# A change to a kernel

A Trainium2 kernel in Tile. Each change is traced through the code before it is run; then its result is given, and at the end why.

## The inputs

The reference program's inputs, by name, type and shape:

~~~text
x: float32 [4, 192, 128, 128]
L0_conv_w_qkv: float32 [768, 192, 1, 1]
L0_conv_w_dw: float32 [768, 1, 3, 3]
L0_conv_w_proj: float32 [192, 192, 1, 1]
L0_conv_w_fc1: float32 [12, 192, 1, 1]
L0_conv_b_fc1: float32 [12]
L0_conv_w_fc2: float32 [192, 12, 1, 1]
L0_conv_b_fc2: float32 [192]
L0_conv_temperature: float32 [8, 1, 1]
L1_conv_pos_w: float32 [192, 1, 3, 3]
L1_conv_pos_b: float32 [192]
L1_conv_qkv_w: float32 [576, 192]
L1_conv_proj_w: float32 [192, 192]
~~~

## The kernel

This version passes the check below. Parts that the changes do not touch are left out, as marked.

~~~python
from contextlib import ExitStack
import concourse.bass as bass
import concourse.tile as tile
from concourse import mybir
from concourse._compat import with_exitstack
F32 = mybir.dt.float32
BF16 = mybir.dt.bfloat16
AF = mybir.ActivationFunctionType
ALU = mybir.AluOpType
AX = mybir.AxisListType
B, C, H, W = 4, 192, 128, 128
HEADS0 = 8
CH0 = C // HEADS0
RED = 12
NPX = H * W
HALF = 96
G = 64
NG = 3
RB = 4
# ... lines 20 to 25 stand in the diff
GT = NT * 4
QR = 28
def segments(row, n=RB):
    out, done = [], 0
    while done < n:
        slot = (row + done) % RING
        length = min(n - done, RING - slot)
        out.append((slot, length, done))
        done += length
    return out
def dwconv_taps(nc, out, ring, w, row, start):
    slot = row % RING
    start(out, ring[:, slot : slot + RB, 1 : W + 1])
    for t in range(NT):
        if t == 4:
            continue
        dy, dx = t // 3 - 1, t % 3
        for slot, n, o in segments(row + dy):
            nc.vector.scalar_tensor_tensor(
                out[:, o : o + n, :],
                ring[:, slot : slot + n, dx : dx + W],
                w[:, t : t + 1],
                out[:, o : o + n, :],
                ALU.mult,
                ALU.add,
            )
def rows3(t):
    return t.rearrange("p (r w) -> p r w", w=W)
@with_exitstack
def channel_attention_then_dilated_attention(ctx: ExitStack, tc: tile.TileContext, d, out: bass.AP):
    nc = tc.nc
    x = d["x"]
    const = ctx.enter_context(tc.tile_pool(name="const", bufs=1))
    dram = ctx.enter_context(tc.tile_pool(name="dram", bufs=1, space=bass.MemoryType.DRAM))
    def load(pool, name):
# ... lines 61 to 78 stand in the diff
        wts = ctx.enter_context(tc.tile_pool(name="p1w", bufs=1))
        rings = ctx.enter_context(tc.tile_pool(name="p1r", bufs=1))
        xs_p = ctx.enter_context(tc.tile_pool(name="p1x", bufs=4))
        u_p = ctx.enter_context(tc.tile_pool(name="p1u", bufs=4))
        v_p = ctx.enter_context(tc.tile_pool(name="p1v", bufs=6))
        junk_p = ctx.enter_context(tc.tile_pool(name="p1j", bufs=2))
        st = ctx.enter_context(tc.tile_pool(name="p1s", bufs=2))
        ps_u = ctx.enter_context(tc.tile_pool(name="p1pu", bufs=6, space=bass.MemoryType.PSUM))
        ps_g = ctx.enter_context(tc.tile_pool(name="p1pg", bufs=2, space=bass.MemoryType.PSUM))
        wx, wx2, dwv = load(wts, "wx"), load(wts, "wx2"), load(wts, "dwv")
        wl, wl2, dwl = load(wts, "wl"), load(wts, "wl2"), load(wts, "dwl")
        wprojI, wprojT = load(wts, "eye"), load(wts, "wprojT")
        fc1T, bfc1, fc2T, bfc2 = (load(wts, n) for n in ("fc1T", "bfc1", "fc2T", "bfc2"))
        nc.vector.tensor_add(wprojI, wprojI, wprojT)
        ring = rings.tile([128, 3, RING, W + 2], F32, tag="ring", name="ring")
        nc.gpsimd.memset(ring, 0.0)
        for p in range(B // 2):
            im0 = 2 * p
            xsum = st.tile([128, 3, NB], F32, tag="xsum", name=f"xsum{p}")
            xcol = st.tile([128, 3, 2, H], F32, tag="xcol", name=f"xcol{p}")
            xrow = st.tile([128, 3, 3], F32, tag="xrow", name=f"xrow{p}")
            nc.gpsimd.memset(xrow, 0.0)
            if p:
                nc.gpsimd.memset(ring[:, :, RING - 1, :], 0.0)
            for i in range(NB + 1):
                if i < NB:
                    rows = slice(i * RB, (i + 1) * RB)
                    xt = xs_p.tile([128, 3, PX], F32, tag="xt", name=f"xt{p}_{i}")
                    nc.sync.dma_start(
                        xt[:, 0:2, :], x[im0 : im0 + 2, 0:128, rows, :].rearrange("b c h w -> c b (h w)")
                    )
                    for im in range(2):
                        nc.sync.dma_start(
                            xt[im * G : (im + 1) * G, 2, :], x[im0 + im, 128:C, rows, :].rearrange("c h w -> c (h w)")
                        )
                    slot = i * RB % RING
                    us = [u_p.tile([128, 3, PX], F32, tag="us", name=f"us{p}_{i}_{im}") for im in range(2)]
                    for mt in range(3):
                        cols = slice(mt * 128, (mt + 1) * 128)
                        pus = [ps_u.tile([128, PX], F32, tag="pu", name=f"pu{p}_{i}_{mt}_{im}") for im in range(2)]
                        for im in range(2):
                            nc.tensor.matmul(pus[im], wx[:, cols], xt[:, im, :], start=True, stop=False)
                        for im in range(2):
                            half = slice(im * G, (im + 1) * G)
                            nc.tensor.matmul(pus[im], wx2[half, cols], xt[half, 2, :], start=False, stop=True)
                        for im in range(2):
                            nc.scalar.copy(us[im][:, mt, :], pus[im])
                    for im in range(2):
# ... lines 127 to 132 left out
                    for im in range(2):
                        half = slice(im * G, (im + 1) * G)
# ... lines 135 to 137 left out
                    for im in range(2):
                        half = slice(im * G, (im + 1) * G)
                        nc.tensor.matmul(pus[2][half], wx[:, 2 * C + 128 :], xt[:, im, :], start=True, stop=False)
                    for im in range(2):
                        half = slice(im * G, (im + 1) * G)
# ... lines 143 to 163 left out
                for k in range(3):
                    dwconv_taps(
# ... lines 166 to 170 left out
                        lambda o, a, k=k: nc.scalar.activation(o, a, AF.Copy, scale=dwv[:, k, 4:5]),
                    )
                rows = slice(j * RB, (j + 1) * RB)
                nc.sync.dma_start(
                    v_dram[im0 : im0 + 2, 0:128, rows, :].rearrange("b c h w -> c b (h w)"), vts[:, 0:2, :]
                )
                for im in range(2):
                    nc.sync.dma_start(
                        v_dram[im0 + im, 128:C, rows, :].rearrange("c h w -> c (h w)"), vts[im * G : (im + 1) * G, 2, :]
                    )
            gate_bias(nc, st, ps_g, p, xsum, xcol, xrow, wl, wl2, dwl, fc1T, bfc1, fc2T, bfc2, wprojI, biases[p])
def gate_bias(nc, st, ps_g, p, xsum, xcol, xrow, wl, wl2, dwl, fc1T, bfc1, fc2T, bfc2, wprojI, bias):
    small = lambda shape, name: st.tile(shape, F32, tag=name, name=f"{name}{p}")
    tot = small([128, 3], "tot")
    nc.vector.reduce_sum(tot, xsum, axis=AX.X)
    col = small([128, 3, 2], "col")
    nc.vector.reduce_sum(col, xcol, axis=AX.X)
    reach = small([128, 3, 3, 3], "reach")
    cut = small([128, 3, 3, 2], "cut")
    nc.vector.tensor_sub(reach[:, :, :, 1], tot.unsqueeze(2).to_broadcast([128, 3, 3]), xrow)
    for e, c in enumerate((1, 0)):
        nc.vector.tensor_copy(cut[:, :, :, e], col[:, :, c : c + 1].to_broadcast([128, 3, 3]))
        nc.vector.tensor_sub(cut[:, :, 0, e], cut[:, :, 0, e], xcol[:, :, c, H - 1])
# ... lines 194 to 196 left out
    lt = small([HALF, 2, 2, NT], "lt")
    for im in range(2):
        half = slice(im * G, (im + 1) * G)
        pl = ps_g.tile([HALF, 2, NT], F32, tag="pg", name=f"pl{p}_{im}")
        for m in range(2):
            cols = slice(m * HALF, (m + 1) * HALF)
            nc.tensor.matmul(pl[:, m, :], wl[:, cols], taps(reach[:, im]), start=True, stop=False)
            nc.tensor.matmul(pl[:, m, :], wl2[half, cols], taps(reach[half, 2]), start=False, stop=True)
        nc.vector.tensor_mul(lt[:, :, im, :], pl, dwl)
    pool = small([HALF, 2, 2], "pool")
    nc.vector.reduce_sum(pool, lt, axis=AX.X)
    nc.vector.tensor_scalar_mul(pool, pool, 1.0 / NPX)
    pf = ps_g.tile([RED, 2], F32, tag="pg", name=f"pf{p}")
    for s in range(2):
        nc.tensor.matmul(pf, fc1T[:, s, :], pool[:, s, :], start=s == 0, stop=s == 1)
    hid = small([RED, 2], "hid")
    nc.vector.tensor_scalar(hid, pf, bfc1, 0.0, ALU.add, ALU.max)
    pf2 = ps_g.tile([HALF, 2, 2], F32, tag="pg", name=f"pf2{p}")
    for m in range(2):
        nc.tensor.matmul(pf2[:, m, :], fc2T[:, m * HALF : (m + 1) * HALF], hid, start=True, stop=True)
    gate, sig = small([HALF, 2, 2], "gate"), small([HALF, 2, 2], "sig")
    nc.vector.tensor_add(gate, pf2, bfc2.unsqueeze(2).to_broadcast([HALF, 2, 2]))
    nc.scalar.activation(sig, gate, AF.Sigmoid)
# ... lines 220 to 241 stand in the diff
        fin = ctx.enter_context(tc.tile_pool(name="paf", bufs=1))
        ps_c = ctx.enter_context(tc.tile_pool(name="papc", bufs=4, space=bass.MemoryType.PSUM))
        ps_g = ctx.enter_context(tc.tile_pool(name="papg", bufs=2, space=bass.MemoryType.PSUM))
        ps_s = ctx.enter_context(tc.tile_pool(name="paps", bufs=2, space=bass.MemoryType.PSUM))
        same, fold, ones = load(wts, "same"), load(wts, "fold"), load(wts, "ones")
        wph, tempr = load(wts, "wph"), load(wts, "temp")
        logits = fin.tile([CH0, B, HEADS0, CH0], F32, tag="logits", name="logits")
        nq = fin.tile([CH0, B, HEADS0], F32, tag="nq", name="nq")
        nk = fin.tile([CH0, B, HEADS0, CH0], F32, tag="nk", name="nk")
        def convolved(hd, which, pool):
            c0 = which * C + hd * CH0
            full = pool.tile([128, B, W, CH0], F32, tag="conv", name=f"conv{which}_{hd}")
            stats = st.tile([128, B, CH0, 6], F32, tag=f"stats{which}", name=f"stats{which}_{hd}")
            for c4 in range(0, CH0, 4):
                band = band_p.tile([128, 4, 3, 128], F32, tag="band", name=f"band{which}_{hd}_{c4}")
                nc.sync.dma_start(band, d["bands"][:, c0 + c4 : c0 + c4 + 4])
                u = u_p.tile([128, 4, B, W], F32, tag="u", name=f"u{which}_{hd}_{c4}")
                for b in range(B):
                    nc.sync.dma_start(
                        u[:, :, b, :], qk_dram[b, c0 + c4 : c0 + c4 + 4].rearrange("c h w -> h c w")
                    )
                for c in range(4):
                    pc = ps_c.tile([128, B, W], F32, tag="pc", name=f"pc{which}_{hd}_{c4}_{c}")
                    nc.tensor.matmul(pc, band[:, c, 1, :], u[:, c], start=True, stop=False)
                    nc.tensor.matmul(
                        pc[:, :, 1:W], band[:, c, 0, :], u[:, c, :, 0 : W - 1], start=False, stop=False
                    )
                    nc.tensor.matmul(
                        pc[:, :, 0 : W - 1], band[:, c, 2, :], u[:, c, :, 1:W], start=False, stop=True
                    )
                    nc.scalar.copy(full[:, :, :, c4 + c], pc)
                    for b in range(B):
                        nc.vector.bn_stats(stats[:, b, c4 + c, :], pc[:, b, :])
            flat = stats.rearrange("p b c s -> p (b c) s")
            sq = st.tile([128, B, CH0], F32, tag=f"sq{which}", name=f"sq{which}_{hd}")
# ... lines 277 to 279 left out
            nc.vector.tensor_scalar_mul(sqf, sqf, float(W // 2))
# ... lines 281 to 283 left out
        def products(hd, q, sq, k, sk):
            gram = ps_g.tile([HALF, B, HALF], F32, tag="gram", name=f"gram{hd}")
            for b in range(B):
                for w in range(0, W, 4):
                    four = lambda a: a[:, b, w : w + 4, :].rearrange("p w c -> p (w c)")
                    nc.tensor.matmul(gram[:, b, :], four(q), four(k), start=w == 0, stop=w + 4 == W)
            kept = st.tile([HALF, B, CH0, 4], F32, tag="kept", name=f"kept{hd}")
            nc.vector.tensor_mul(
                kept,
                gram.rearrange("p b (w c) -> p b c w", w=4),
                same.unsqueeze(1).unsqueeze(1).to_broadcast([HALF, B, CH0, 4]),
            )
            part = st.tile([HALF, B * CH0], F32, tag="part", name=f"part{hd}")
            nc.vector.reduce_sum(part, kept.rearrange("p b c w -> p (b c) w"), axis=AX.X)
            sm = ps_s.tile([CH0, 2 * B * CH0 + B], F32, tag="sm", name=f"sm{hd}")
            nc.tensor.matmul(sm[:, : B * CH0], fold, part, start=True, stop=True)
            nc.tensor.matmul(
                sm[:, B * CH0 : 2 * B * CH0], ones[:, :CH0], sk.rearrange("p b c -> p (b c)"), start=True, stop=True
            )
            for b in range(B):
                nc.tensor.matmul(
                    sm[:, 2 * B * CH0 + b : 2 * B * CH0 + b + 1], sq[:, b, :], ones[:, :1], start=True, stop=True
                )
            by_image = lambda a: a.rearrange("p (b c) -> p b c", b=B)
            nc.vector.tensor_copy(logits[:, :, hd, :], by_image(sm[:, : B * CH0]))
            nc.vector.tensor_copy(nk[:, :, hd, :], by_image(sm[:, B * CH0 : 2 * B * CH0]))
            nc.vector.tensor_copy(nq[:, :, hd], sm[:, 2 * B * CH0 :])
# ... lines 311 to 314 left out
        for n in (nq, nk):
            flat = n.rearrange("p b h -> p (b h)") if n is nq else n.rearrange("p b h c -> p (b h c)")
            nc.scalar.activation(flat, flat, AF.Sqrt)
            nc.vector.tensor_scalar_max(flat, flat, 1e-12)
            nc.vector.reciprocal(flat, flat)
        nc.vector.tensor_mul(nq, nq, tempr.unsqueeze(1).to_broadcast([CH0, B, HEADS0]))
        nh = B * HEADS0
        rows = logits.rearrange("p b h c -> p (b h) c")
        wide = lambda a: a.unsqueeze(2).to_broadcast([CH0, nh, CH0])
        nc.vector.tensor_mul(rows, rows, nk.rearrange("p b h c -> p (b h) c"))
        nc.vector.tensor_mul(rows, rows, wide(nq.rearrange("p b h -> p (b h)")))
        top, tot = fin.tile([CH0, nh], F32, tag="top", name="top"), fin.tile([CH0, nh], F32, tag="tot", name="tot")
        nc.vector.tensor_reduce(top, rows, AX.X, ALU.max)
        nc.vector.tensor_sub(rows, rows, wide(top))
        nc.scalar.activation(rows, rows, AF.Exp)
        nc.vector.reduce_sum(tot, rows, axis=AX.X)
        nc.vector.reciprocal(tot, tot)
        nc.vector.tensor_mul(rows, rows, wide(tot))
        for b in range(B):
            mixed = fin.tile([CH0, HEADS0, C], F32, tag="mixed", bufs=2, name=f"mixed{b}")
            for hd in range(0, HEADS0, 2):
                pm = ps_c.tile([128, B, W], F32, tag="pc", name=f"pm{b}_{hd}")
                two = pm.rearrange("p b w -> p (b w)")[:CH0, : 2 * C].rearrange("p (h o) -> p h o", h=2)
                for e in range(2):
# ... lines 339 to 551 stand in the diff
    eye = np.eye(C, dtype=f).reshape(2, HALF, C).transpose(1, 0, 2)
    pick = np.zeros((128, QR + 32), f)
    pick[np.arange(128), QR + np.arange(128) // HD1] = 1
    order = np.zeros((128, NS), f)
    for col in range(NS):
        order[col // 4 % 4 * 32 + col // 16 * 4 + col % 4, col] = 1
    spread = np.zeros((3, NT, 4, NT, 4, HD1), f)
    for t in range(NT):
        for h in range(4):
            spread[:, t, h, t, h] = 1
    import ml_dtypes
    bf = ml_dtypes.bfloat16
    return {
        "same": np.repeat(np.eye(4, dtype=f), CH0, axis=0),
        "fold": np.tile(np.eye(CH0, dtype=f), (4, 1)),
        "ones": np.ones((128, CH0), f),
        "eye": eye,
        "pick": pick,
        "order": order,
        "spread": spread.reshape(NS, NT, 128).astype(bf),
        "ident16": np.eye(128, dtype=f).astype(bf),
    }
def _laid_out(inputs):
    import numpy as np
    a = {k: np.asarray(v) for k, v in inputs.items()}
    wq = a["L0_conv_w_qkv"][:, :, 0, 0]
    dw = a["L0_conv_w_dw"][:, 0].reshape(4 * C, NT)
    wproj = a["L0_conv_w_proj"][:, :, 0, 0]
    w1 = a["L1_conv_qkv_w"]
    def halves(w):
        return w.reshape(2, HALF, -1).transpose(1, 0, 2)
# ... lines 583 to 595 stand in the diff
        return np.stack([w[:128], w[:128], rest(w)], axis=1)
    bands = np.zeros((H, 2 * C, 3, H), dw.dtype)
    taps = dw[: 2 * C].reshape(2 * C, 3, 3)
    for dy in range(3):
        o = np.arange(max(0, 1 - dy), min(H, H + 1 - dy))
        bands[o + dy - 1, :, :, o] = taps[:, dy, :]
    wx = wq[: 3 * C].T
    out = {
        "x": a["x"],
        "wx": wx[:128],
        "wx2": rest(wx),
        "bands": bands,
        "wl": wq[3 * C :].T[:128],
        "wl2": rest(wq[3 * C :].T),
        "dwl": halves(dw[3 * C :]),
        "wprojT": halves(wproj.T),
        "fc1T": halves(a["L0_conv_w_fc1"][:, :, 0, 0].T),
        "bfc1": a["L0_conv_b_fc1"].reshape(RED, 1),
        "fc2T": a["L0_conv_w_fc2"][:, :, 0, 0].T,
        "bfc2": a["L0_conv_b_fc2"].reshape(2, HALF).T,
# ... lines 616 to 626 stand in the diff
def build(arrays):
    import concourse.bacc as bacc
    nc = bacc.Bacc("TRN2", target_bir_lowering=False, num_devices=1)
    d = {
        n: nc.dram_tensor(f"in_{n}", a.shape, mybir.dt.from_np(a.dtype), kind="ExternalInput").ap()
        for n, a in arrays.items()
    }
    out = nc.dram_tensor("out_0", (B, C, H, W), F32, kind="ExternalOutput").ap()
    with tile.TileContext(nc) as tc:
        channel_attention_then_dilated_attention(tc, d, out)
    return nc
def kernel(**inputs):
    from concourse.bass_utils import run_bass_kernel_spmd
    arrays = _laid_out(inputs)
    nc = build(arrays)
    r = run_bass_kernel_spmd(nc, [{f"in_{n}": v for n, v in arrays.items()}], core_ids=[0])
    return r.results[0]["out_0"]
~~~

## The check

Each version is built for the chip and then run in the instruction-level simulator with its race detector on. The run must end, and the outputs must be finite and agree with the reference within bounds. A version can fail by a data race, a semaphore race, a deadlock, NaN or inf, wrong values, a read of memory that it has not written, or a refusal by the build. The simulator fills memory that was never written with NaN and refuses most reads of bytes that still belong to an earlier tile. Tile gives a tile its slot at its first write; tiles of one tag take their slots in the order in which the code first writes them, while other ready work may be reordered; a deadlock over slots is found when the kernel is built.

## Change 1, to the kernel above

~~~diff
--- before.py
+++ after.py
@@ -20,6 +20,7 @@
 NB = H // RB
 PX = RB * W
 RING = 12
+RING_K, RING_V = 16, 20
 NT = 9
 HD1 = 32
 NS = NG * NT * 4
@@ -61,18 +62,20 @@
         t = pool.tile(list(d[name].shape), d[name].dtype, tag=name, name=name)
         nc.sync.dma_start(t, d[name])
         return t
-    mixes, biases = [], []
+    wp1 = load(const, "wp1")
+    mix1, mix2, biases = [], [], []
+    for b in range(B):
+        mix1.append(const.tile([128, C], F32, tag=f"mix1{b}", name=f"mix1{b}"))
+        mix2.append(const.tile([128, C], F32, tag=f"mix2{b}", name=f"mix2{b}"))
+        nc.sync.dma_start(mix2[b][0:G], d["wp2"])
     for p in range(B // 2):
-        mix = const.tile([128, NG, NG, 128], F32, tag=f"mix{p}", name=f"mix{p}")
-        nc.gpsimd.memset(mix, 0.0)
-        mixes.append(mix)
         biases.append(const.tile([128, NG], F32, tag=f"bias{p}", name=f"bias{p}"))
     qk_dram = dram.tile([B, 2 * C, H, W], F32, tag="qk_dram", name="qk_dram")
     v_dram = dram.tile([B, C, H, W], F32, tag="v_dram", name="v_dram")
     mix_dram = dram.tile([B, C, C], F32, tag="mix_dram", name="mix_dram")
     project(tc, d, x, load, qk_dram, v_dram, biases)
-    channel_attention(tc, d, load, qk_dram, mix_dram, mixes)
-    second_pass(tc, d, x, load, mixes, biases, v_dram, out)
+    channel_attention(tc, d, load, qk_dram, mix_dram, mix1, mix2)
+    second_pass(tc, d, x, load, wp1, mix1, mix2, biases, v_dram, out)
 def project(tc, d, x, load, qk_dram, v_dram, biases):
     nc = tc.nc
     with ExitStack() as ctx:
@@ -220,22 +223,17 @@
     nc.vector.tensor_mul(gate, gate, sig)
     pb = ps_g.tile([128, NG], F32, tag="pg", name=f"pb{p}")
     for im in range(2):
-        for m in range(NG):
+        half = slice(im * G, (im + 1) * G)
+        for to, cols in ((pb[:, im : im + 1], slice(0, 128)), (pb[half, 2:3], slice(128, C))):
             for s in range(2):
-                nc.tensor.matmul(
-                    pb[im * G : (im + 1) * G, m : m + 1],
-                    wprojI[:, s, m * G : (m + 1) * G],
-                    gate[:, s, im : im + 1],
-                    start=s == 0,
-                    stop=s == 1,
-                )
+                nc.tensor.matmul(to, wprojI[:, s, cols], gate[:, s, im : im + 1], start=s == 0, stop=s == 1)
     nc.vector.tensor_copy(bias, pb)
-def channel_attention(tc, d, load, qk_dram, mix_dram, mixes):
+def channel_attention(tc, d, load, qk_dram, mix_dram, mix1, mix2):
     nc = tc.nc
     with ExitStack() as ctx:
         wts = ctx.enter_context(tc.tile_pool(name="paw", bufs=1))
         band_p = ctx.enter_context(tc.tile_pool(name="pab", bufs=4))
-        u_p = ctx.enter_context(tc.tile_pool(name="pau", bufs=4))
+        u_p = ctx.enter_context(tc.tile_pool(name="pau", bufs=3))
         q_p = ctx.enter_context(tc.tile_pool(name="paq", bufs=1))
         k_p = ctx.enter_context(tc.tile_pool(name="pak", bufs=1))
         st = ctx.enter_context(tc.tile_pool(name="pas", bufs=2))
@@ -339,213 +337,286 @@
                     nc.tensor.matmul(two[:, e, :], logits[:, b, hd + e, :], wph[:, hd + e, :], start=True, stop=True)
                 nc.vector.tensor_copy(mixed[:, hd : hd + 2, :], two)
             nc.sync.dma_start(mix_dram[b].rearrange("(h c) o -> c h o", c=CH0), mixed)
-            p0 = (b % 2) * G
-            for k in range(NG):
-                nc.sync.dma_start(
-                    mixes[b // 2][p0 : p0 + G, k, :, p0 : p0 + G],
-                    mix_dram[b, k * G : (k + 1) * G, :].rearrange("c (m o) -> c m o", o=G),
-                )
-def second_pass(tc, d, x, load, mixes, biases, v_dram, out):
+            nc.sync.dma_start(mix1[b], mix_dram[b, 0:128, :])
+            nc.sync.dma_start(mix2[b][G:128], mix_dram[b, 128:C, :])
+def second_pass(tc, d, x, load, wp1, mix1, mix2, biases, v_dram, out):
     nc = tc.nc
     with ExitStack() as ctx:
-        wts = ctx.enter_context(tc.tile_pool(name="p2w", bufs=1))
-        rings = ctx.enter_context(tc.tile_pool(name="p2r", bufs=1))
-        xp = ctx.enter_context(tc.tile_pool(name="p2x", bufs=3))
-        w4 = ctx.enter_context(tc.tile_pool(name="p2a", bufs=4))
-        w3 = ctx.enter_context(tc.tile_pool(name="p2b", bufs=3))
-        w2 = ctx.enter_context(tc.tile_pool(name="p2c", bufs=2))
-        w1 = ctx.enter_context(tc.tile_pool(name="p2d", bufs=1))
-        ps_c = ctx.enter_context(tc.tile_pool(name="p2pc", bufs=2, space=bass.MemoryType.PSUM))
-        ps_e = ctx.enter_context(tc.tile_pool(name="p2pe", bufs=3, space=bass.MemoryType.PSUM))
-        ps_s = ctx.enter_context(tc.tile_pool(name="p2ps", bufs=1, space=bass.MemoryType.PSUM))
-        wp, wqkv, wo = (load(wts, n) for n in ("wp", "wqkv", "wo"))
-        posw, posb = (load(wts, n) for n in ("posw", "posb"))
+        pool = lambda name, bufs, **kw: ctx.enter_context(tc.tile_pool(name=name, bufs=bufs, **kw))
+        wts, rings = pool("p2w", 1), pool("p2r", 1)
+        in_p, y_p, w5, w4, w3, w2, w1 = (
+            pool(f"p2{c}", n) for c, n in (("x", 2), ("y", 4), ("a", 5), ("b", 4), ("c", 3), ("d", 2), ("e", 1))
+        )
+        psum = lambda name, bufs: pool(name, bufs, space=bass.MemoryType.PSUM)
+        ps_c, ps_e, ps_q, ps_y, ps_s, ps_t = (
+            psum(f"p2p{c}", n) for c, n in (("c", 2), ("e", 2), ("q", 1), ("y", 1), ("s", 1), ("t", 1))
+        )
+        wq1, wq2, wo, posw, posb = (load(wts, n) for n in ("wq1", "wq2", "wo", "posw", "posb"))
         pick, order, spread, ident16 = (load(wts, n) for n in ("pick", "order", "spread", "ident16"))
         nc.vector.tensor_scalar_add(posw[:, :, 4], posw[:, :, 4], 1.0)
-        hring = rings.tile([128, NG, RING, W + 2], F32, tag="hring", name="hring")
-        kring = rings.tile([128, NG, RING, W + 6], F32, tag="kring", name="kring")
-        vring = rings.tile([128, NG, RING, W + 6], F32, tag="vring", name="vring")
+        hring = rings.tile([128, 3, RING, W + 2], F32, tag="hring", name="hring")
+        kring = rings.tile([128, NG, RING_K, W + 6], F32, tag="kring", name="kring")
+        vring = rings.tile([128, NG, RING_V, W + 6], F32, tag="vring", name="vring")
         nc.gpsimd.memset(hring, 0.0)
-        def mm3(ps, w, m, rhs, start=True, stop=True):
-            for k in range(NG):
-                nc.tensor.matmul(ps, w[:, k, m, :], rhs[k], start=start and k == 0, stop=stop and k == NG - 1)
-        for p in range(B // 2):
-            mix, bias = mixes[p], biases[p]
-            qs = {}
-            if p:
-                nc.gpsimd.memset(hring[:, :, RING - 1, :], 0.0)
-            def layer0(i):
-                xt = xp.tile([128, NG, PX], F32, tag="xt", name=f"x{p}_{i}")
-                vt = xp.tile([128, NG, PX], F32, tag="vt", name=f"v{p}_{i}")
-                for t, of in ((xt, x), (vt, v_dram)):
-                    for im in range(2):
-                        nc.sync.dma_start(
-                            t[im * G : (im + 1) * G],
-                            of[2 * p + im, :, i * RB : (i + 1) * RB, :].rearrange("(g c) h w -> c g (h w)", c=G),
-                        )
-                xt, vs = ([t[:, k, :] for k in range(NG)] for t in (xt, vt))
-                slot = i * RB % RING
-                for m in range(NG):
-                    pc = ps_c.tile([128, PX], F32, tag="pc", name=f"ph{p}_{i}_{m}")
-                    mm3(pc, wp, m, xt, stop=False)
-                    mm3(pc, mix, m, vs, start=False)
+        mm = nc.tensor.matmul
+        work, tiles = [], {}
+        halves2 = [slice(0, G), slice(G, 128)]
+        def at(t, f, *args):
+            work.append((t, len(work), f, args))
+        def runs(n, dy, size, reflect):
+            p, i = divmod(n, NB)
+            out = []
+            for o in range(RB):
+                r = i * RB + o + dy
+                if not 0 <= r < H:
+                    if not reflect:
+                        continue
+                    r = -r if r < 0 else 2 * (H - 1) - r
+                slot = (p * H + r) % size
+                if out and out[-1][0] + out[-1][1] == slot and out[-1][2] + out[-1][1] == o:
+                    out[-1][1] += 1
+                else:
+                    out.append([slot, 1, o])
+            return out
+        def loads(n):
+            p, i = divmod(n, NB)
+            rows = slice(i * RB, (i + 1) * RB)
+            t = tiles["in", n] = in_p.tile([128, 6, PX], F32, tag="in", name=f"in{n}")
+            for e, of in enumerate((x, v_dram)):
+                of = of[2 * p : 2 * p + 2, :, rows, :]
+                nc.sync.dma_start(t[:, 2 * e : 2 * e + 2, :], of[:, 0:128].rearrange("b c h w -> c b (h w)"))
+                nc.sync.dma_start(t[halves2[e], 4:6, :], of[:, 128:C].rearrange("b c h w -> c b (h w)"))
+        def plan_h(n):
+            p, i = divmod(n, NB)
+            slot = n * RB % RING
+            def product(m, j):
+                if j == 0:
+                    tiles["ph", n, m] = ps_c.tile([128, PX], F32, tag="pc", name=f"ph{n}_{m}")
+                ps, t = tiles["ph", n, m], tiles["in", n]
+                for im in range(2):
+                    if m < 2 and m != im:
+                        continue
+                    w = (wp1, mix1[2 * p + im], mix2[2 * p + im])[j]
+                    to, cols = (ps, slice(0, 128)) if m < 2 else (ps[halves2[im]], slice(128, C))
+                    mm(to, w[:, cols], t[:, 2 * j + im, :], start=j == 0, stop=j == 2)
+                if j == 2:
                     nc.scalar.activation(
-                        hring[:, m, slot : slot + RB, 1 : W + 1], rows3(pc), AF.Identity, bias=bias[:, m : m + 1]
-                    )
-                if i == NB - 1:
-                    nc.gpsimd.memset(hring[:, :, H % RING, :], 0.0)
-            def position(i):
-                ys = []
+                        hring[:, m, slot : slot + RB, 1 : W + 1],
+                        rows3(tiles.pop(("ph", n, m))),
+                        AF.Identity,
+                        bias=biases[p][:, m : m + 1],
+                    )
+            for m in range(3):
+                for j in range(3):
+                    at(n + 0.6 + 0.4 * (3 * m + j) / 9, product, m, j)
+        def plan_conv(n):
+            slot = n * RB % RING
+            def centre(k):
+                if k == 0:
+                    tiles["y", n] = y_p.tile([128, 3, PX], F32, tag="y", name=f"y{n}")
+                acc = tiles["pa", n, k] = ps_y.tile([128, PX], F32, tag="pa", name=f"pa{n}_{k}")
+                nc.scalar.activation(
+                    rows3(acc),
+                    hring[:, k, slot : slot + RB, 1 : W + 1],
+                    AF.Identity,
+                    bias=posb[:, k : k + 1],
+                    scale=posw[:, k, 4:5],
+                )
+            def tap(k, t, last):
+                acc = rows3(tiles["pa", n, k])
+                to = rows3(tiles["y", n][:, k, :]) if last else acc
+                for slot, length, o in runs(n, t // 3 - 1, RING, False):
+                    nc.vector.scalar_tensor_tensor(
+                        to[:, o : o + length, :],
+                        hring[:, k, slot : slot + length, t % 3 : t % 3 + W],
+                        posw[:, k, t : t + 1],
+                        acc[:, o : o + length, :],
+                        ALU.mult,
+                        ALU.add,
+                    )
+            for k in range(3):
+                at(n + 2 + (8 * k + 0.2) / 24, centre, k)
+                for j, t in enumerate((0, 1, 2, 6, 7, 8, 3, 5)):
+                    at(n + 2 + (8 * k + j + 0.9) / 24, tap, k, t, j == 7)
+        def project(to, n, col, j):
+            y = tiles["y", n]
+            for im in range(2):
+                half = halves2[im]
+                if j == 0:
+                    mm(to[half], wq1[:, col : col + G], y[:, im, :], start=True, stop=False)
+                else:
+                    mm(to[half], wq2[half, col : col + G], y[half, 2, :], start=False, stop=True)
+        def plan_kv(n):
+            def product(which, g, j):
+                if j == 0:
+                    tiles["pkv", n, which, g] = ps_c.tile([128, PX], F32, tag="pc", name=f"pkv{n}_{which}_{g}")
+                ps = tiles["pkv", n, which, g]
+                project(ps, n, which * C + g * G, j)
+                if j == 0:
+                    return
+                del tiles["pkv", n, which, g]
+                ring, size = (kring, RING_K) if which == 1 else (vring, RING_V)
+                slot, pad = n * RB % size, g + 1
+                rows = ring[:, g, slot : slot + RB, :]
+                nc.scalar.copy(rows[:, :, 3 : 3 + W], rows3(ps))
+                nc.gpsimd.tensor_copy(rows[:, :, 3 - pad : 3], rows[:, :, 3 + pad : 3 : -1])
+                nc.gpsimd.tensor_copy(rows[:, :, 3 + W : 3 + W + pad], rows[:, :, W + 1 : W + 1 - pad : -1])
+            for which in (1, 2):
                 for g in range(NG):
-                    y = w4.tile([128, PX], F32, tag="y", name=f"y{p}_{i}_{g}")
-                    dwconv_taps(
-                        nc,
-                        rows3(y),
-                        hring[:, g],
-                        posw[:, g, :],
-                        i * RB,
-                        lambda o, a, g=g: nc.scalar.activation(
-                            o, a, AF.Identity, bias=posb[:, g : g + 1], scale=posw[:, g, 4:5]
-                        ),
-                    )
-                    ys.append(y)
-                return ys
-            def qkv(i, ys):
-                slot = i * RB % RING
-                q = w2.tile([128, NG, PX], F32, tag="q", name=f"q{p}_{i}")
-                qs[i] = q
+                    for j in range(2):
+                        at(n + 3 + 0.42 * (6 * (which - 1) + 2 * g + j) / 12, product, which, g, j)
+        def windows(ring, size, n, g, t):
+            dil = g + 1
+            dy, dx = (t // 3 - 1) * dil, (t % 3 - 1) * dil
+            for slot, length, o in runs(n, dy, size, True):
+                yield ring[:, g, slot : slot + length, 3 + dx : 3 + dx + W], slice(o * W, (o + length) * W)
+        def plan_scores(n):
+            t0 = n + 4.65
+            def query(g):
+                q = tiles["q", n, g] = ps_q.tile([128, PX], F32, tag="q", name=f"q{n}_{g}")
+                for j in range(2):
+                    project(q, n, g * G, j)
+            def prod(g, t):
+                q = tiles["q", n, g]
+                to = tiles["prod", n, g, t] = w3.tile([128, PX], F32, tag="prod", name=f"prod{n}_{g}_{t}")
+                for win, px in windows(kring, RING_K, n, g, t):
+                    nc.vector.tensor_mul(rows3(to[:, px]), rows3(q[:, px]), win)
+            def pick_sums(g, t):
+                k = g * NT + t
+                row, quad = divmod(k, 4)
+                if k == 0:
+                    tiles["sc", n] = ps_s.tile([128, PX], F32, tag="sc", name=f"sc{n}")
+                mm(
+                    tiles["sc", n][quad * 32 : (quad + 1) * 32, :],
+                    pick[:, QR - 4 * row : QR - 4 * row + 32],
+                    tiles.pop(("prod", n, g, t)),
+                    start=row == 0,
+                    stop=k + 4 >= NG * NT,
+                )
+            for g in range(NG):
+                at(t0 + (NT * g + 0.1) / 27, query, g)
+                for t in range(NT):
+                    at(t0 + (NT * g + t + 0.5) / 27, prod, g, t)
+                    at(t0 + (NT * g + t + 2.0) / 27, pick_sums, g, t)
+        def plan_softmax(n):
+            t0 = n + 5.65
+            nh = RB * NG
+            by_tap = lambda a: a.rearrange("p r (g t f) -> p (r g) t f", t=NT, f=4)
+            over = lambda a: a.rearrange("p r (g t f) -> p (r g) f t", t=NT, f=4)
+            wide = lambda a: a.unsqueeze(2).to_broadcast([128, nh, NT, 4])
+            whole = lambda a: a.rearrange("p r (g c) -> p (r g) c", c=GT)
+            part = lambda s: tiles["parts", n][:, :, :, s, :].rearrange("p r g c -> p (r g) c")
+            def reorder():
+                s_sb = w1.tile([128, PX], F32, tag="s_sb", name=f"s{n}")
+                nc.scalar.copy(s_sb, tiles.pop(("sc", n)))
+                st = tiles["st", n] = ps_t.tile([128, RB, NS], F32, tag="st", name=f"st{n}")
+                for r in range(RB):
+                    mm(st[:, r, :], s_sb[:, r * W : (r + 1) * W], order, start=True, stop=True)
+            def top():
+                mx = tiles["mx", n] = w2.tile([128, nh, 4], F32, tag="mx", name=f"mx{n}")
+                nc.vector.tensor_reduce(mx, over(tiles["st", n]), AX.X, ALU.max)
+            def below():
+                e = tiles["e", n] = w2.tile([128, RB, NS], F32, tag="e", name=f"e{n}")
+                nc.vector.tensor_sub(by_tap(e), by_tap(tiles.pop(("st", n))), wide(tiles.pop(("mx", n))))
+                nc.scalar.activation(e, e, AF.Exp, scale=HD1**-0.5)
+            def total():
+                sm = tiles["sm", n] = w2.tile([128, nh, 4], F32, tag="sm", name=f"sm{n}")
+                nc.vector.reduce_sum(sm, over(tiles["e", n]), axis=AX.X)
+                nc.vector.reciprocal(sm, sm)
+            def divide():
+                e = tiles["e", n]
+                nc.gpsimd.tensor_mul(by_tap(e), by_tap(e), wide(tiles.pop(("sm", n))))
+            def part0():
+                tiles["parts", n] = w2.tile([128, RB, NG, 3, GT], BF16, tag="parts", name=f"parts{n}")
+                nc.scalar.copy(part(0), whole(tiles["e", n]))
+            def rest():
+                e = whole(tiles["e", n])
+                nc.gpsimd.tensor_sub(e, e, part(0))
+            def part1():
+                nc.scalar.copy(part(1), whole(tiles["e", n]))
+            def part2():
+                nc.gpsimd.tensor_sub(part(2), whole(tiles.pop(("e", n))), part(1))
+            def transposed(g):
+                parts = tiles["parts", n]
+                pe = ps_t.tile([128, RB, NS], F32, tag="st", name=f"pe{n}_{g}").bitcast(BF16)
+                pe = pe.rearrange("p r c -> p (r c)")[:NS, :PX]
+                for r in range(RB):
+                    nc.tensor.transpose(
+                        pe[:, r * W : (r + 1) * W], parts[:, r, g].rearrange("p s c -> p (s c)"), ident16
+                    )
+                e_sb = tiles["e_sb", n, g] = w2.tile([NS, PX], BF16, tag=f"e_sb{g}", name=f"e_sb{n}_{g}")
+                nc.scalar.copy(e_sb, pe)
+            for t, f in (
+                (0.045, reorder),
+                (0.07, top),
+                (0.09, below),
+                (0.14, total),
+                (0.16, divide),
+                (0.19, part0),
+                (0.21, rest),
+                (0.24, part1),
+                (0.26, part2),
+            ):
+                at(t0 + t, f)
+            for g in range(NG):
+                at(t0 + 0.31 + 0.04 * g, transposed, g)
+        def plan_mixed(n):
+            p, i = divmod(n, NB)
+            t0 = n + 6.1
+            def expand(g, t):
+                ex = tiles["ex", n, g, t] = ps_e.tile([128, PX], F32, tag="ex", name=f"ex{n}_{g}_{t}")
+                mm(ex, spread[:, t, :], tiles["e_sb", n, g], start=True, stop=True)
+            def term(g, t):
+                ex = tiles.pop(("ex", n, g, t))
+                if t == 0:
+                    to = tiles["acc", n, g] = w5.tile([128, PX], F32, tag="acc", name=f"acc{n}_{g}")
+                else:
+                    to = w4.tile([128, PX], F32, tag="term", name=f"term{n}_{g}_{t}")
+                for win, px in windows(vring, RING_V, n, g, t):
+                    nc.vector.tensor_mul(rows3(to[:, px]), rows3(ex[:, px]), win)
+                if t:
+                    acc = tiles["acc", n, g]
+                    nc.gpsimd.tensor_add(acc, acc, to)
+            def outputs(m, g):
+                if m == 0 and g == 0:
+                    tiles["o", n] = w2.tile([128, 3, PX], F32, tag="o", name=f"o{n}")
+                if g == 0:
+                    tiles["po", n, m] = [
+                        ps_c.tile([128, PX], F32, tag="pc", name=f"po{n}_{m}_{e}") for e in range(2 - m)
+                    ]
+                ps, acc, o = tiles["po", n, m], tiles["acc", n, g], tiles["o", n]
+                for im in range(2):
+                    half = halves2[im]
+                    to, cols = (ps[0][half], slice(128, C)) if m else (ps[im], slice(0, 128))
+                    mm(to, wo[half, g, cols], acc[half], start=g == 0, stop=g == NG - 1)
+                if g < NG - 1:
+                    return
+                rows = slice(i * RB, (i + 1) * RB)
+                for e in range(2 - m):
+                    nc.scalar.copy(o[:, 2 * m + e, :], ps[e])
+                if m == 0:
+                    nc.sync.dma_start(
+                        out[2 * p : 2 * p + 2, 0:128, rows, :].rearrange("b c h w -> c b (h w)"), o[:, 0:2, :]
+                    )
+                    return
+                for im in range(2):
+                    nc.sync.dma_start(
+                        out[2 * p + im, 128:C, rows, :].rearrange("c h w -> c (h w)"), o[halves2[im], 2, :]
+                    )
+            for g in range(NG):
+                for t in range(NT):
+                    at(t0 + (NT * g + t - 0.6) / 27, expand, g, t)
+                    at(t0 + (NT * g + t + 0.7) / 27, term, g, t)
+            for m in range(2):
                 for g in range(NG):
-                    pad = g + 1
-                    for which, ring in ((0, None), (1, kring), (2, vring)):
-                        pc = ps_c.tile([128, PX], F32, tag="pc", name=f"pq{p}_{i}_{g}_{which}")
-                        mm3(pc, wqkv, which * NG + g, ys)
-                        if ring is None:
-                            nc.scalar.copy(q[:, g, :], pc)
-                            continue
-                        rows = ring[:, g, slot : slot + RB, :]
-                        nc.scalar.copy(rows[:, :, 3 : 3 + W], rows3(pc))
-                        nc.gpsimd.tensor_copy(rows[:, :, 3 - pad : 3], rows[:, :, 3 + pad : 3 : -1])
-                        nc.gpsimd.tensor_copy(
-                            rows[:, :, 3 + W : 3 + W + pad], rows[:, :, W + 1 : W + 1 - pad : -1]
-                        )
-                        cols = slice(3 - pad, 3 + W + pad)
-                        if i == 0:
-                            for r in range(1, pad + 1):
-                                nc.gpsimd.tensor_copy(ring[:, g, RING - r, cols], ring[:, g, r, cols])
-            def reflect_below():
-                for g in range(NG):
-                    pad = g + 1
-                    cols = slice(3 - pad, 3 + W + pad)
-                    for ring in (kring, vring):
-                        for r in range(1, pad + 1):
-                            nc.gpsimd.tensor_copy(
-                                ring[:, g, (H - 1 + r) % RING, cols], ring[:, g, (H - 1 - r) % RING, cols]
-                            )
-            def windows(ring, i, g, t):
-                dil = g + 1
-                dy, dx = (t // 3 - 1) * dil, (t % 3 - 1) * dil
-                for slot, n, o in segments(i * RB + dy):
-                    yield ring[:, g, slot : slot + n, 3 + dx : 3 + dx + W], slice(o * W, (o + n) * W)
-            def scores(i):
-                q = qs.pop(i)
-                sc = ps_s.tile([128, PX], F32, tag="sc", name=f"sc{p}_{i}")
-                for n in range(NG * NT):
-                    g, t = divmod(n, NT)
-                    row, quad = divmod(n, 4)
-                    prod = w3.tile([128, PX], F32, tag="prod", name=f"prod{p}_{i}_{n}")
-                    for win, px in windows(kring, i, g, t):
-                        nc.vector.tensor_mul(rows3(prod[:, px]), rows3(q[:, g, px]), win)
-                    nc.tensor.matmul(
-                        sc[quad * 32 : (quad + 1) * 32, :],
-                        pick[:, QR - 4 * row : QR - 4 * row + 32],
-                        prod,
-                        start=row == 0,
-                        stop=n + 4 >= NG * NT,
-                    )
-                s_sb = w1.tile([128, PX], F32, tag="s_sb", name=f"s{p}_{i}")
-                nc.scalar.copy(s_sb, sc)
-                return s_sb
-            def softmax(i, s_sb):
-                st = ps_s.tile([128, RB, NS], F32, tag="st", name=f"st{p}_{i}")
-                for r in range(RB):
-                    nc.tensor.matmul(st[:, r, :], s_sb[:, r * W : (r + 1) * W], order, start=True, stop=True)
-                nh = RB * NG
-                e = w2.tile([128, RB, NS], F32, tag="e", name=f"e{p}_{i}")
-                mx = w2.tile([128, nh, 4], F32, tag="mx", name=f"mx{p}_{i}")
-                sm = w2.tile([128, nh, 4], F32, tag="sm", name=f"sm{p}_{i}")
-                by_tap = lambda a: a.rearrange("p r (g t f) -> p (r g) t f", t=NT, f=4)
-                over = lambda a: a.rearrange("p r (g t f) -> p (r g) f t", t=NT, f=4)
-                wide = lambda a: a.unsqueeze(2).to_broadcast([128, nh, NT, 4])
-                nc.vector.tensor_reduce(mx, over(st), AX.X, ALU.max)
-                nc.vector.tensor_sub(by_tap(e), by_tap(st), wide(mx))
-                nc.scalar.activation(e, e, AF.Exp, scale=HD1**-0.5)
-                nc.vector.reduce_sum(sm, over(e), axis=AX.X)
-                nc.vector.reciprocal(sm, sm)
-                nc.vector.tensor_mul(by_tap(e), by_tap(e), wide(sm))
-                parts = w2.tile([128, RB, NG, 3, GT], BF16, tag="parts", name=f"parts{p}_{i}")
-                part = lambda s: parts[:, :, :, s, :].rearrange("p r g c -> p (r g) c")
-                whole = e.rearrange("p r (g c) -> p (r g) c", c=GT)
-                nc.scalar.copy(part(0), whole)
-                nc.vector.tensor_sub(whole, whole, part(0))
-                nc.scalar.copy(part(1), whole)
-                nc.vector.tensor_sub(part(2), whole, part(1))
-                return parts
-            def weights(i, parts):
-                tr = []
-                for g in range(NG):
-                    pe = ps_s.tile([128, PX], BF16, tag="pe", name=f"pe{p}_{i}_{g}")
-                    for r in range(RB):
-                        nc.tensor.transpose(
-                            pe[:NS, r * W : (r + 1) * W], parts[:, r, g].rearrange("p s c -> p (s c)"), ident16
-                        )
-                    e_sb = w1.tile([NS, PX], BF16, tag=f"e_sb{g}", name=f"e_sb{p}_{i}_{g}")
-                    nc.scalar.copy(e_sb, pe[:NS, :])
-                    tr.append(e_sb)
-                return tr
-            def mixed(i, e_sb):
-                accs = []
-                for g in range(NG):
-                    acc = w4.tile([128, PX], F32, tag="acc", name=f"acc{p}_{i}_{g}")
-                    for t in range(NT):
-                        n = g * NT + t
-                        ex = ps_e.tile([128, PX], F32, tag="ex", name=f"ex{p}_{i}_{n}")
-                        nc.tensor.matmul(ex, spread[:, t, :], e_sb[g], start=True, stop=True)
-                        term = acc
-                        if t:
-                            term = w3.tile([128, PX], F32, tag="term", name=f"term{p}_{i}_{n}")
-                        for win, px in windows(vring, i, g, t):
-                            nc.vector.tensor_mul(rows3(term[:, px]), rows3(ex[:, px]), win)
-                        if t:
-                            nc.gpsimd.tensor_add(acc, acc, term)
-                    accs.append(acc)
-                for m in range(NG):
-                    pc = ps_c.tile([128, PX], F32, tag="pc", name=f"po{p}_{i}_{m}")
-                    mm3(pc, wo, m, accs)
-                    o = w3.tile([128, PX], F32, tag="o", name=f"o{p}_{i}_{m}")
-                    nc.scalar.copy(o, pc)
-                    for im in range(2):
-                        nc.sync.dma_start(
-                            out[2 * p + im, m * G : (m + 1) * G, i * RB : (i + 1) * RB, :].rearrange(
-                                "c h w -> c (h w)"
-                            ),
-                            o[im * G : (im + 1) * G, :],
-                        )
-            for i in range(1, NB + 4):
-                a = i - 4
-                if a == NB - 1:
-                    reflect_below()
-                if a >= 0:
-                    s_sb = scores(a)
-                    e = softmax(a, s_sb)
-                if 0 <= i - 1 < NB:
-                    layer0(i - 1)
-                if a >= 0:
-                    e_sb = weights(a, e)
-                ys = position(i - 2) if 0 <= i - 2 < NB else None
-                if a >= 0:
-                    mixed(a, e_sb)
-                if ys is not None:
-                    qkv(i - 2, ys)
+                    at(n + 7.42 + 0.03 * (3 * m + g), outputs, m, g)
+        for n in range(2 * NB):
+            at(n - 0.5, loads, n)
+            for plan in (plan_h, plan_conv, plan_kv, plan_scores, plan_softmax, plan_mixed):
+                plan(n)
+        with tc.manual_schedule():
+            for _, _, f, args in sorted(work, key=lambda w: w[:2]):
+                f(*args)
 def _shapes_only():
     import numpy as np
     f = np.float32
@@ -583,13 +654,6 @@
     def twice(w):
         g = w.reshape(NG, G, -1).transpose(1, 0, 2)
         return np.concatenate([g, g])
-    def pair(w):
-        m = w.shape[0] // G
-        t = w.reshape(m, G, NG, G).transpose(3, 2, 0, 1)
-        z = np.zeros((2, G, NG, m, 2, G), w.dtype)
-        z[0, :, :, :, 0] = t
-        z[1, :, :, :, 1] = t
-        return z.reshape(128, NG, m, 128)
     def rest(w):
         return np.concatenate([w[128:], w[128:]])
     def by_tile(w):
@@ -616,11 +680,13 @@
         "temp": np.broadcast_to(a["L0_conv_temperature"].reshape(1, HEADS0), (CH0, HEADS0)),
         "wph": wproj.T.reshape(HEADS0, CH0, C).transpose(1, 0, 2),
         "dwv": by_tile(dw[2 * C : 3 * C]),
-        "wp": pair(wproj),
-        "posw": twice(a["L1_conv_pos_w"].reshape(C, NT)),
-        "posb": twice(a["L1_conv_pos_b"].reshape(C, 1))[:, :, 0],
-        "wqkv": pair(w1),
-        "wo": pair(a["L1_conv_proj_w"]),
+        "wp1": wproj.T[:128],
+        "wp2": wproj.T[128:],
+        "posw": by_tile(a["L1_conv_pos_w"].reshape(C, NT)),
+        "posb": by_tile(a["L1_conv_pos_b"].reshape(C, 1))[:, :, 0],
+        "wq1": w1.T[:128],
+        "wq2": rest(w1.T),
+        "wo": twice(a["L1_conv_proj_w"].T),
         **_shapes_only(),
     }
     return {k: np.ascontiguousarray(v) for k, v in out.items()}
~~~

### Trace

1. The hunks in order.
- Constants: `RING_K, RING_V = 16, 20`.
- Entry: `wp1`, four `mix1`, four `mix2` [128, 192] in `const` in place of two `mix`; `wp2` fills `mix2[b][0:G]`.
- `gate_bias`: `pb` columns become image 0, image 1, leftover channels.
- `channel_attention`: `u_p` 4 to 3; the mixing matrix goes to `mix1[b]` and `mix2[b][G:128]`.
- `second_pass`: rewritten as timed items, sorted and issued under `tc.manual_schedule()`; new tags, eight PSUM buffers, three rings, reflection by row index.
- Host: `pair` goes; `wp1`, `wp2`, `wq1`, `wq2` appear; `posw`, `posb`, `wo` change layout.

2. Do `wp1`, `mix1`, `mix2` match their moving operands? `loads` puts x channels 0:128 of two images in planes 0, 1 and v in 2, 3. Planes 4, 5 hold x's last 64 channels on partitions 0:64 (`halves2[0]`) and v's on 64:128. `product` reads `t[:, 2 * j + im, :]`: j=2 meets `mix2`, whose lower half is `wp2` (wproj.T rows 128:192) and whose upper half is `mix_dram[b, 128:C, :]`. Both halves are written, by the two DMAs, under those names. Each plane is written whole, and the match is exact.

3. Is the new bias layout consistent? In `product`, m=0 takes only im=0, m=1 only im=1, and m=2 writes `ps[halves2[im]]` with columns 128:C. `hring[:, m]` is therefore image 0, image 1, leftovers. `pb[:, im]` and `pb[half, 2:3]` follow the same order. Could a start there ruin another column? The Trainium skill's PSUM page says a first matmul clears bits over the bank in its quadrants and leaves data. Each pair s=0, s=1 finishes before the next start, so finished sums stand.

4. Host shapes. `by_tile` gives `posw` [128, 3, 9] and `posb` [128, 3]. `w1.T` is [192, 576], so `wq1` is [128, 576] and `wq2` is its last 64 rows twice. `wo` is [128, 3, 192], inputs split by group and duplicated for the images. `wq2[half, ...]` meets `y[half, 2, :]`; `wo[half, g, cols]` meets `acc[half]`. Contracted partitions agree in each.

5. Accumulation groups of `project`: j=0 starts partitions 0:64 and 64:128 of one bank, then j=1 adds. Does the second start erase the first image's bits? The halves lie in different quadrants, so no. The j=1 row tiles also write different quadrants. In `outputs` for m=0 the two images use `ps[0]` and `ps[1]`, separate tiles; for m=1 they use separate partition halves. The score groups stay one quadrant each.

6. Slots, with issue in sorted order, times relative to n. A tag can deadlock if a new tile's first write precedes the last use of the tile it replaces.
- `in`, 2: load at -0.5, last read 0.956; tile n+2 loads at 1.5.
- `pa`, 1: centre (8k+0.2)/24, last tap (8k+7.9)/24, next centre (8k+8.2)/24.
- `y`, 4: first write 2.33 (tap j=7), last read by `query` g=2 at 4.65+18.1/27 = 5.32; tile n+4 begins at 6.33.
- `q`, 1: queries at 9g+0.1, last product 9g+8.5, in 27ths; next 9g+9.1.
- `prod`, 3: written at 0.5, read at 2.0; the third later comes at 3.5.
- `sc`, 1: first write 4.724, last pick 4.65+28/27 = 5.687, `reorder` 5.695, next tile 5.724.

7. `sc` is narrow: does the reorder copy come after pick 26? 5.687 against 5.695, yes, and before 5.724.
- `st`, 1: scores 5.695 to 5.74; the three transposes 5.96, 6.00, 6.04 each end with their copy; next 6.695.
- `e_sb`, 2: written by 6.04, first expand 6.1-0.6/27 = 6.078, last 7.04, third writer 7.96.
- `ex`, 2: written k-0.6, read k+0.7, reused k+1.4.
- `acc`, 5: tile (n,0) last read at 7.51; five later is (n+1,2), first written 7.1+18.7/27 = 7.79.
- `pc`, 2, shared by three users, in fractions of a step: key/value 0 to 0.385 one at a time; outputs 0.42 to 0.48 (two tiles), 0.51 to 0.57 (one); `ph` 0.6 to 0.956 one at a time. Never more than two live.
Every replaced tile is finished first in issue order, so no circular wait arises from these tags.

8. `hring`, 12 rows, three blocks. Block n+3 lands on block n, at n+3.689, 3.822, 3.956 for planes 0, 1, 2. Conv n+1 still wants the last row of block n in taps 0, 1, 2. Are they issued first? Plane 2: n+3+(16+2.9)/24 = 3.788, before 3.956. Plane 1: 3.454, before 3.822. The order `(0, 1, 2, 6, 7, 8, 3, 5)` closes it. Block n+2, for the bottom taps, is complete at 2.956, before n+3. The write-after-read wait follows from issue order.

9. The last tap is t=5, dy=0, so `runs` gives one run of four rows and y is written whole. At n=0 tap 0 skips row -1: runs are [0, 3, 1]. At n=31 row 128 is skipped, and at n=32 row -1 of image pair two is skipped, so the removed memsets are not missed. Columns 0 and W+1 keep the first memset's zeros.

10. `kring`: block n written 3.0 to 3.2, scores n (4.67 to 5.63) read blocks n-1 to n+1, and n+1 is written by 4.2. Block n+4 overwrites from 7.0; the last reader of block n, scores n+1, ends at 6.63. `vring`: the last reader of block n is mixed n+1 at 8.09; block n+5's v starts its copies at 8+0.42·7/12 = 8.245. Both hold.

11. Reflection: n=0, dil 3, dy=-3 maps -3, -2, -1, 0 to 3, 2, 1, 0, four single runs; n=31 with +3 gives 127, 126, 125, 124. Middle trip n=10, dy=-1, K: rows 39..42 mod 16 are 7..10, one run. Wrap 15 to 0 does not merge, since 16 is not 0. Side columns 3-pad to 2+W+pad are written by the three copies, and the windows reach exactly dil = pad. No unwritten column is read.

12. Operand legality. The taps read SBUF `hring` and PSUM `acc`: one PSUM tensor, as the vector page requires; `prod` and `term` likewise. GpSimd works on `e`, `sm`, `parts`, `acc`, `term`, all SBUF. ScalarE writes fp32 to PSUM. The transpose output is a bf16 view: [128, 4, 216] becomes 864 wide, cut to [108, 512]; each 128-element run is even and word-aligned, all written before the copy.

13. Space: PSUM 2+2+1+1+1+1 = 8 banks. SBUF per partition: rings 76,608, inputs 24,576, y 24,576, weights 10,264, acc/term/prod 24,576, w2 27,840, s_sb 2,048, const about 6,936: near 197 KB against about 208 KiB. Earlier phases shrink.

14. No fault was found. The riskiest access is block n+3's write into `hring` over rows that conv n+1 reads, closed by the tap order tuple. What remains is the behaviour of `tc.manual_schedule`. The forecast is that the version passes.

Verdict before the run: it passes the check (chance of passing: 85 in 100).

### Result

The version passed the check. It also gave the right result on a Trainium2 chip.

## Why change 1 passed

A near version deadlocked:

~~~text
DeadlockException: Deadlock detected!
Tile pkv4_1_2_12843 (needed by I-12844, InstMatmult from kernel.py::446) is waiting for a slot of tag 'pc' of pool 'p2pc' (bufs=2); all of that tag's slots are held by po0_0_0_12839, po0_0_1_12840.
Tile prod2_1_7_12866 (needed by I-12867, InstTensorTensor from kernel.py::483) is waiting for a slot of tag 'prod' of pool 'p2c' (bufs=3); all of that tag's slots are held by prod2_1_4_12816, prod2_1_5_12831, prod2_1_6_12849.
If the tiles on a line above must be live at the same time, raise bufs= for their tag or give some of them another tag.
  line 707, in kernel: nc = build(arrays)
  line 701, in build: with tile.TileContext(nc) as tc:
~~~

From that version to this one:

~~~diff
--- before.py
+++ after.py
@@ -465,5 +465,5 @@
                 for g in range(NG):
                     for j in range(2):
-                        at(n + 3 + 0.6 * (6 * (which - 1) + 2 * g + j) / 12, product, which, g, j)
+                        at(n + 3 + 0.42 * (6 * (which - 1) + 2 * g + j) / 12, product, which, g, j)
         def windows(ring, size, n, g, t):
             dil = g + 1
@@ -610,5 +610,5 @@
             for m in range(2):
                 for g in range(NG):
-                    at(n + 7.2 + 0.05 * (3 * m + g), outputs, m, g)
+                    at(n + 7.42 + 0.03 * (3 * m + g), outputs, m, g)
         for n in range(2 * NB):
             at(n - 0.5, loads, n)
~~~

The place most easily broken is tag `pc`: two buffers shared by `ph`, `pkv` and `po`, while `outputs` with m=0 keeps both from g=0 to g=2. Within a step the passing times are `pkv` 0 to 0.385 (`0.42 * ... / 12`), `po` 0.42 to 0.57 (`7.42 + 0.03 * (3 * m + g)`) and `ph` 0.6 to 0.956, so the three users take turns.

The near version spread `pkv` over 0 to 0.55 (`0.6 *`) and `po` over 0.2 to 0.45 (`7.2 + 0.05 *`). `pkv4_1_2` starts at 7 + 0.6·4/12 = 7.2, together with `po0_0_0` and `po0_0_1`. Their ids are lower, so they took both slots, and would release them only after g=2 at 7.30. I-12844 comes before those later matmuls. Under `tc.manual_schedule()` TensorE's matmuls are issued in the sorted order, so the matmul waiting for a slot stands in front of the ones that would free it.

The `prod` line of the message is likely a consequence: `prod2_1_4` is picked at 6.65 + 15/27 = 7.206, behind the stuck matmul. The deciding rule, that a tile waits until its tag has a free slot, comes from the message.

The trace in hindsight. The forecast was right. Step 7 decided it: its three `pc` intervals, recounted, are disjoint, and no more than two tiles are live. Step 12 is false in "as the vector page requires": the limit of one PSUM tensor input for a VectorE instruction is stated on the PSUM page; the operands do obey it. Step 14 ranks the `hring` overwrite as riskiest, but the near version broke at `pc`, which step 7 had closed. The 2,048-byte tags, PSUM banks and SBUF total of step 13 recount correctly. The result settles step 14's doubt about `tc.manual_schedule`: this issue order builds without a deadlock and runs on the chip.

To carry over. In a hand-ordered schedule where several users share one PSUM tag, list each user's first write and last read within a step. Check that the live tiles never exceed `bufs`, above all where one user holds several slots across later matmuls on an in-order engine.
